# A change to a kernel

A Trainium2 kernel in Tile for eight cores. Each change is traced through the code before it is run; then its result is given, and at the end why.

## The inputs

From the reference program:

~~~python
kernel_name = 'mk_macaron_d1_jaxref_r8_c119d0'
~~~

The reference program's inputs, by name, type and shape, before any split over the cores:

~~~text
L0_attn_hidden_states: bfloat16 [4, 512, 256]
L0_attn_wq_a: bfloat16 [256, 64]
L0_attn_q_a_norm_w: bfloat16 [64]
L0_attn_wq_b: bfloat16 [64, 2048]
L0_attn_wkv_a: bfloat16 [256, 128]
L0_attn_kv_a_norm_w: bfloat16 [64]
L0_attn_wkv_b: bfloat16 [64, 2048]
L0_attn_wo: bfloat16 [1024, 256]
L0_ffn_gate_kernel: bfloat16 [256, 8]
L0_ffn_w0_kernel: bfloat16 [8, 256, 512]
L0_ffn_w1_kernel: bfloat16 [8, 256, 512]
L0_ffn_wo_kernel: bfloat16 [8, 512, 256]
~~~

## The kernel

This version passes the check below. Parts that the changes do not touch are left out, as marked.

~~~python
import contextlib
import functools
import math
import ml_dtypes
import numpy as np
import concourse.bass as bass
from concourse import mybir
from concourse.libnrt import (
    PhysicalAddress,
    get_dma_mask_from_physical,
    logical_to_physical_core_id,
)
P = 128
BF = mybir.dt.bfloat16
F32 = mybir.dt.float32
I32 = mybir.dt.int32
ACT = mybir.ActivationFunctionType
ALU = mybir.AluOpType
NE, EMB, MLP, NH, T = 8, 256, 512, 16, 256
NP = NH // 2
SCALE = 128 ** -0.5
KVW = 512 + 130
CAP = 64
ALL = [list(range(8))]
def input_shard_spec():
    return {"L0_attn_hidden_states": (("core_a", "core_b"), "hbm", None)}
def _rope_tables():
    dim, seq, base, factor, orig = 64, 512, 10000.0, 40.0, 512
    def mscale(scale, m):
        return 1.0 if scale <= 1 else 0.1 * m * math.log(scale) + 1.0
    ex = np.arange(0, dim, 2, dtype=np.float64) / dim
    extra = 1.0 / base**ex
    inter = 1.0 / (factor * base**ex)
    def corr(n):
        return dim * math.log(orig / (n * 2 * math.pi)) / (2 * math.log(base))
    low = max(math.floor(corr(32.0)), 0)
    high = min(math.ceil(corr(1.0)), dim - 1)
    if low == high:
        high = high + 0.001
    ramp = np.clip((np.arange(dim // 2, dtype=np.float64) - low) / (high - low), 0.0, 1.0)
    mask = 1.0 - ramp
    inv = inter * (1.0 - mask) + extra * mask
    fr = np.outer(np.arange(seq, dtype=np.float64), inv)
    emb = np.concatenate([fr, fr], axis=-1)
    msc = mscale(factor, 0.707) / mscale(factor, 0.0)
    return (np.cos(emb) * msc).astype(np.float32), (np.sin(emb) * msc).astype(np.float32)
@functools.cache
def _phys(logical, node):
    return logical_to_physical_core_id(logical, node, trn_type="TRN2")
def kernel(tc, ins, outs):
    nc = tc.nc
    V, S, G, PE, SP = nc.vector, nc.scalar, nc.gpsimd, nc.tensor, nc.sync
    ET = mybir.EngineType
# ... lines 54 to 79 left out
    ):
        peer = ap_.tile([P, KVW], BF, name="peer")
        gat = ap_.tile([P, 8, 2, EMB], BF, name="gat")
        dwarm = wp.tile([P, 512], BF, name="dwarm")
# ... lines 84 to 89 left out
        x_sb = ap_.tile([P, 2, EMB], BF, name="x_sb")
        cst = wp.tile([P, 320], BF, name="cst")
        idb, tri, iota = cst[:, 0:128], cst[:, 128:256], cst[:, 256:320]
        SP.dma_start(out=x_sb[:, 0, :], in_=x_in[0, 0:P])
        wg16 = wp.tile([P, 2, NE], BF, name="wg16")
        S.dma_start(out=x_sb[:, 1, :], in_=x_in[0, P:T])
        S.dma_start(out=cst[:], in_=cst_d[:, :])
        wgf = wp.tile([P, 2, 2, NE], F32, name="wgf")
        ones = wp.tile([P, P], BF, name="ones")
        idf = wp.tile([P, P], F32, name="idf")
        G.memset(ones[:], 1.0)
        w0 = [wp.tile([P, 2, MLP], BF, name=f"w0_{e}") for e in range(NE)]
        w1 = [wp.tile([P, 2, MLP], BF, name=f"w1_{e}") for e in range(NE)]
        wo = [wp.tile([P, 4, EMB], BF, name=f"wo_{e}") for e in range(NE)]
        def load_expert(e):
            SP.dma_start(out=w0[e][:], in_=ins["L0_ffn_w0_kernel"][e].rearrange("(k p) m -> p k m", p=P))
            SP.dma_start(out=w1[e][:], in_=ins["L0_ffn_w1_kernel"][e].rearrange("(k p) m -> p k m", p=P))
            SP.dma_start(out=wo[e][:], in_=ins["L0_ffn_wo_kernel"][e].rearrange("(k p) m -> p k m", p=P))
        wqn = wp.tile([64, NH, 64], BF, name="wqn")
        wqp = wp.tile([64, NH, 64], BF, name="wqp")
        wkn = wp.tile([64, NH, 64], BF, name="wkn")
        wvn = wp.tile([64, NH, 64], BF, name="wvn")
        wao = wp.tile([P, NP, EMB], BF, name="wao")
        wa = wp.tile([P, 2, 256], BF, name="wa")
        nw = wp.tile([P, 2], BF, name="nw")
        ktab = wp.tile([P, 2, 2, 64], F32, name="ktab")
        qtab = wp.tile([P, 2, T], F32, name="qtab")
# ... lines 117 to 131 left out
        SP.dma_start(out=nw[0:64, 1:2], in_=ins["L0_attn_kv_a_norm_w"][:].unsqueeze(1))
        SP.dma_start(out=nw[64:128, 1:2], in_=ins["L0_attn_kv_a_norm_w"][:].unsqueeze(1))
        SP.dma_start(out=ktab[:], in_=ktab_d[bass.ds(half, 1)].rearrange("o p t c d -> (o p) t c d"))
        SP.dma_start(out=qtab[:], in_=qtab_d[bass.ds(half, 1)].rearrange("o p c d -> (o p) c d"))
        SP.dma_start(out=wao[:], in_=ins["L0_attn_wo"].rearrange("(q r) n -> r q n", r=P))
        mhalf = wp.tile([P, 2], F32, name="mhalf")
        eps5 = wp.tile([P, 1], F32, name="eps5")
        dum = wp.tile([P, 8], F32, name="dum")
        kc = wp.tile([P, 2], BF, name="kc")
        G.memset(kc[:, 0:1], 4.0)
        G.memset(kc[:, 1:2], 128.0)
        G.memset(mhalf[:], -0.5)
        V.memset(dum[:], 0.0)
        def table(func, dep):
            S.activation(out=dum[0:1, 0:1], in_=dep, func=func)
        def rsqrt_pool(dst, var, eps):
            ve = wk.tile(list(var.shape), F32, name="ve")
            V.tensor_scalar(out=ve[:], in0=var, scalar1=eps, scalar2=None, op0=ALU.add)
            G.tensor_tensor(out=dst, in0=ve[:], in1=mhalf[:, 0:var.shape[1]], op=ALU.pow)
        def rsqrt_act(dst, var, eps):
            ln = wk.tile(list(var.shape), F32, name="lnv")
            S.activation(out=ln[:], in_=var, func=ACT.Ln, bias=eps[:])
            S.activation(out=dst, in_=ln[:], func=ACT.Exp, scale=-0.5)
        def warm(n, cols=512):
            t = ps.tile([P, 512], F32, name="h")
            for _ in range(n):
                PE.matmul(out=t[:, 0:cols], lhsT=dwarm[:, 0:128], rhs=dwarm[:, 0:cols], start=True, stop=True)
        def ln_stats(src):
            st = wk.tile([P, 6], F32, name="bnst")
            mv = wk.tile([P, 2], F32, name="mv")
            V.bn_stats(out=st[:], in_=src)
            V.bn_aggr(out=mv[:], in_=st[:])
            return mv
        fsl = ap_.tile([P, 2, T], BF, name="fsl")
        fit = ap_.tile([P, 4, T], BF, name="fit")
        fs = ap_.tile([P, 32], F32, name="fs")
        class Ffn:
            def __init__(self, src, tag, final):
                self.src, self.tag, self.final = src, tag, final
                self.acc = [src[:, t, :] for t in range(2)]
                def pair(shape, dt, name):
                    return [ap_.tile(shape, dt, name=f"{name}{tag}{t}") for t in range(2)]
                self.xTT = ap_.tile([P, 2, 2, P], BF, name="xT" + tag)
# ... lines 175 to 183 left out
                self.itp = [ap_.tile([P, 4, P], BF, name=f"itp{e}") if final is not None and tag == "b" else None for e in range(NE)]
                self.yp[0] = [wk.tile([P, EMB], BF, name=f"yp{t}") for t in range(2)]
                for t in range(2):
                    G.memset(self.yp[0][t][64 * t:64 * t + 64], 0.0)
            def stats(self, t):
                mv = ln_stats(self.src[:, t, :])
                rstd = wk.tile([P, 2], F32, name="rstd")
                rsqrt_pool(rstd[:, 0:1], mv[:, 1:2], 1e-5)
                self.mv[t] = mv, rstd
            def rhalf(self, t):
                rstd = self.mv[t][1]
                G.tensor_scalar(out=rstd[:, 1:2], in0=rstd[:, 0:1], scalar1=-0.5, scalar2=None, op0=ALU.mult)
            def norm(self, t):
                mv, rstd = self.mv[t]
                V.tensor_scalar(out=self.xh[t][:], in0=self.src[:, t, :], scalar1=mv[:, 0:1], scalar2=rstd[:, 0:1],
                                op0=ALU.subtract, op1=ALU.mult)
            def flip(self, t, cp=None, big=False):
                pT = ps.tile([P, 2, P], BF, name="h") if big else pm.tile([P, 2, P], BF, name="m")
                for k in range(2):
                    PE.transpose(out=pT[:, k, :], in_=self.xh[t][:, k * P:(k + 1) * P], identity=idb)
                (cp or V.tensor_copy)(out=self.xT[t], in_=pT[:])
            def gate_t(self, t, cp):
                pT = pm.tile([P, 2, P], self.src.dtype, name="m")
                for k in range(2):
                    PE.transpose(out=pT[:, k, :], in_=self.src[:, t, k * P:(k + 1) * P], identity=idb if self.src.dtype == BF else idf[:])
                cp(out=self.gT[t][:], in_=pT[:])
            def gate_mm(self, t):
                lgp = self.gt[t] = pm.tile([P, NE], F32, name="m")
                for k in range(2):
                    PE.matmul(out=lgp[:], lhsT=self.gT[t][:, k, :], rhs=wgf[:, t, k, :], start=(k == 0), stop=(k == 1))
            def gate_a(self, t):
                m8 = wk.tile([P, 8], F32, name="m8")
                V.max(out=m8[:], in_=self.gt[t][:])
                self.gt[t] = self.gt[t], m8
            def gate_b(self, t, th=True):
                lg, m8 = self.gt[t]
                V.tensor_scalar(out=self.mkb[t][:], in0=lg[:], scalar1=m8[:, 1:2], scalar2=0.25, op0=ALU.is_ge, op1=ALU.mult)
                self.lgm = getattr(self, "lgm", {})
                lgs = wk.tile([P, NE], F32, name="lgs")
                V.tensor_copy(out=lgs[:], in_=lg[:])
                self.lgm[t] = lgs, m8
                if th:
                    self.gate_th(t)
            def gate_th(self, t):
                lg, m8 = self.lgm[t]
                rstd = self.mv[t][1]
                nb = wk.tile([P, 1], F32, name="nb")
                V.tensor_scalar(out=nb[:], in0=m8[:, 0:1], scalar1=m8[:, 1:2], scalar2=rstd[:, 1:2], op0=ALU.add, op1=ALU.mult)
                self.th[t] = wk.tile([P, NE], F32, name="th")
                S.activation(out=self.th[t][:], in_=lg[:], func=ACT.Tanh, bias=nb[:], scale=rstd[:, 0:1])
            def gate_p(self, t):
                pos = pm.tile([P, NE], F32, name="m")
                PE.matmul(out=pos[:], lhsT=tri, rhs=self.mkb[t][:], start=True, stop=True)
                self.gt[t] = pos
            def gate_c(self, t):
                pos = self.gt[t]
                pm_ = wk.tile([P, NE], BF, name="posm")
                V.scalar_tensor_tensor(out=pm_[:], in0=self.mkb[t][:], scalar=-128.0, in1=pos[:], op0=ALU.mult, op1=ALU.add)
                self.gt[t] = pm_
            def gate_w(self, t):
                V.scalar_tensor_tensor(out=self.cw[t][:], in0=self.th[t][:], scalar=1.0, in1=self.mkb[t][:], op0=ALU.add, op1=ALU.mult)
            def gate_d(self, t):
                V.tensor_tensor(out=self.oh[t][:], in0=iota.unsqueeze(1).to_broadcast([P, NE, CAP]),
                                in1=self.gt[t][:].unsqueeze(2).to_broadcast([P, NE, CAP]), op=ALU.is_equal)
            def gate_e(self, t):
                G.tensor_tensor(out=self.ohw[t][:], in0=self.oh[t][:],
                                in1=self.cw[t][:].unsqueeze(2).to_broadcast([P, NE, CAP]), op=ALU.mult)
            def flip_oh(self, t):
                pT = pm.tile([P, 4, P], BF, name="m")
                for p in range(4):
                    PE.transpose(out=pT[:, p, :], in_=self.ohw[t][:, 2 * p:2 * p + 2, :].rearrange("p a b -> p (a b)"), identity=idb)
                V.tensor_copy(out=self.ohwT[t][:], in_=pT[:])
            def _hid(self, key, e, rhs, mid=None):
                for w, wt in enumerate((w0[e], w1[e])):
                    hp = ps.tile([P, 4, P], F32, name="h")
# ... lines 259 to 262 left out
                    if w == 0:
                        sl = self.sl = wk.tile([P, 4, P], BF, name="sl")
# ... lines 265 to 267 left out
                self.h1[key] = hp, sl
            def hid(self, e, t, mid=None):
                self._hid((e, t), e, lambda k: self.xT[t][:, k, :], mid)
            def mul(self, *key):
                hp, sl = self.h1.pop(key)
                it = self.its[key] = wk.tile([P, 4, P], BF, name="it")
                V.tensor_tensor(out=it[:], in0=hp[:], in1=sl[:], op=ALU.mult)
            def proj(self, *key):
                it = self.its.pop(key)
                if key not in self.ys:
                    self.ys[key] = pm.tile([P, EMB], F32, name="m")
                y = self.ys[key]
                for m in range(4):
                    PE.matmul(out=y[:], lhsT=it[:, m, :], rhs=wo[key[0]][:, m, :], start=(m == 0), stop=(m == 3))
            def add(self, e, t):
                y = self.ys.pop((e, t))
                dst = wk.tile([P, EMB], F32, name="accs")
                col = e ^ t
                V.scalar_tensor_tensor(out=dst[:], in0=y[:], scalar=self.cw[t][:, col:col + 1], in1=self.acc[t],
                                       op0=ALU.mult, op1=ALU.add)
                self.acc[t] = dst[:]
            def gather(self, p):
                xg = pm.tile([P, 2, 2, P], F32, name="m")
                first = 1 if p == 0 else 0
                for t in range(2):
                    for k in range(2):
                        for i in range(first, 2):
                            off = (i ^ t) * CAP
                            PE.matmul(out=xg[:, i, k, off:off + CAP], lhsT=self.xh[t][:, k * P:(k + 1) * P],
                                      rhs=self.oh[t][:, 2 * p + (i ^ t), :], start=True, stop=True)
                x = self.xg[p] = wk.tile([P, 2, 2, P], BF, name="xgs")
                S.copy(out=x[:, first:2], in_=xg[:, first:2])
            def shid(self, e):
                p, i = e // 2, e % 2
                self._hid((e,), e, lambda k: self.xg[p][:, i, k, :])
            def gatherh(self, p, t):
                xg = pm.tile([P, 2, 2, CAP], F32, name="m")
                first = 1 if p == 0 else 0
                for k in range(2):
                    for i in range(first, 2):
                        PE.matmul(out=xg[:, i, k, :], lhsT=self.xh[t][:, k * P:(k + 1) * P],
                                  rhs=self.oh[t][:, 2 * p + (i ^ t), :], start=True, stop=True)
                x = self.xg[p, t] = wk.tile([P, 2, 2, CAP], BF, name="xgh")
                S.copy(out=x[:, first:2], in_=xg[:, first:2])
            def flowh(self, e, t):
                p, i = e // 2, e % 2
                hp = ps.tile([P, 2, 4, CAP], F32, name="h")
                for w, wt in enumerate((w0[e], w1[e])):
                    for m in range(4):
                        for k in range(2):
                            PE.matmul(out=hp[:, w, m, :], lhsT=wt[:, k, m * P:(m + 1) * P], rhs=self.xg[p, t][:, i, k, :],
                                      start=(k == 0), stop=(k == 1))
                sl = wk.tile([P, 4, CAP], BF, name="slh")
                S.activation(out=sl[:], in_=hp[:, 0], func=ACT.Silu)
                self.h1[e, t, "h"] = hp, sl
            def mulh(self, e, t):
                hp, sl = self.h1.pop((e, t, "h"))
                if (e,) not in self.its:
                    self.its[e,] = self.itp[e]
                off = (e % 2 ^ t) * CAP
                V.tensor_tensor(out=self.its[e,][:, :, off:off + CAP], in0=hp[:, 1], in1=sl[:], op=ALU.mult)
            def yout(self, e):
                p, i = e // 2, e % 2
                y = self.ys.pop((e,))
                if i == 0:
                    self.yp[p] = [wk.tile([P, EMB], BF, name=f"yp{t}") for t in range(2)]
                yp = self.yp[p]
                cp = S.copy if e == 7 or self.tag == "b" else V.tensor_copy
                cp(out=yp[1 - i][64:128], in_=y[64:128])
                cp(out=yp[i][0:64], in_=y[0:64])
            def scatter(self, p):
                if p == 0:
                    self.sx = pm.tile([P, 2, EMB], F32, name="m")
                for t in range(2):
                    PE.matmul(out=self.sx[:, t, :], lhsT=self.ohwT[t][:, p, :], rhs=self.yp[p][t][:],
                              start=(p == 0 and t == 0), stop=(p == 3), skip_group_check=True)
            def finish(self, t):
                V.tensor_tensor(out=self.final[:, t, :], in0=self.sx[:, t, :], in1=self.acc[t], op=ALU.add)
            def flag(self, bad=None):
                fl = pm.tile([1, 48], F32, name="m")
                n = 14
                for lo, t, c0, c1 in ((0, 0, 1, 8), (7, 1, 2, 8), (13, 1, 0, 1)):
                    PE.matmul(out=fl[:, lo:lo + c1 - c0], lhsT=kc[:, 0:1], rhs=self.mkb[t][:, c0:c1], start=True, stop=True)
                if bad is not None:
                    n = 46
                    PE.matmul(out=fl[:, 14:46], lhsT=kc[:, 1:2], rhs=bad, start=True, stop=True)
                fi = ap_.tile([1, 1], I32, name="flag" + self.tag)
                V.tensor_reduce(out=fi[:], in_=fl[:, 0:n], axis=mybir.AxisListType.X, op=ALU.max)
                return fi
            def dense(self, experts, clear, hp=None):
                hp = hp or [[ps.tile([P, 2, T], F32, name="h") for _ in range(2)] for _ in range(2)]
                for e in experts:
                    for w, wt in enumerate((w0[e], w1[e])):
                        for m in range(4):
                            for k in range(2):
                                PE.matmul(out=hp[m // 2][w][:, m % 2, :].rearrange("p (t c) -> p t c", t=2),
                                          lhsT=wt[:, k, m * P:(m + 1) * P], rhs=self.xTT[:, :, k, :], start=(k == 0), stop=(k == 1))
                    for j in range(2):
                        S.activation(out=fsl[:], in_=hp[j][0][:], func=ACT.Silu)
                        V.tensor_tensor(out=fit[:, 2 * j:2 * j + 2, :], in0=hp[j][1][:], in1=fsl[:], op=ALU.mult)
                    for t in range(2):
                        y = hp[t][0][:, 0, :]
                        for m in range(4):
                            PE.matmul(out=y, lhsT=fit[:, m, t * P:(t + 1) * P], rhs=wo[e][:, m, :], start=(m == 0), stop=(m == 3))
                        col = e ^ t
                        V.scalar_tensor_tensor(out=self.acc[t], in0=y, scalar=self.cw[t][:, col:col + 1], in1=self.acc[t],
                                               op0=ALU.mult, op1=ALU.add)
                if clear:
                    V.memset(self.sx[:], 0.0)
                    for t in range(2):
                        V.memset(self.ohwT[t][:], 0.0)
# ... lines 379 to 399 left out
            def sum_sx(self, t):
                dst = wk.tile([P, EMB], F32, name="accs")
                V.tensor_tensor(out=dst[:], in0=self.sx[:, t, :], in1=self.acc[t], op=ALU.add)
                self.acc[t] = dst[:]
            def add_fin(self, e, t):
                col = e ^ t
                V.scalar_tensor_tensor(out=self.final[:, t, :], in0=self.ys.pop((e, t))[:], scalar=self.cw[t][:, col:col + 1],
                                       in1=self.acc[t], op0=ALU.mult, op1=ALU.add)
            def sparse(self, hooks):
                def flow(e):
                    self.shid(e)
                    self.mul(e)
                def down(e):
                    self.proj(e)
                    self.yout(e)
                def hook(k):
                    for fn in hooks.get(k, ()):
                        fn()
                self.gather(1)
                flow(1)
                hook(1)
                flow(2)
                hook(2)
                down(1)
                flow(3)
                hook(3)
                self.gather(2)
                self.scatter(0)
                down(2)
                flow(4)
                hook(4)
                down(3)
                flow(5)
                hook(5)
                self.gather(3)
                self.scatter(1)
                down(4)
                flow(6)
                hook(6)
                down(5)
                flow(7)
                self.scatter(2)
                hook(7)
                down(6)
                down(7)
                hook(8)
                self.scatter(3)
        qsc = wp.tile([64, 1], F32, name="qsc")
        ksc = wp.tile([P, 2], F32, name="ksc")
        vsc = wp.tile([P, 1], F32, name="vsc")
        WB = wp.tile([64, NH, 32, 2], BF, name="WB")
        WkBD = wp.tile([P, NP, 128], BF, name="WkBD")
        WvBD = wp.tile([P, NP, 128], BF, name="WvBD")
        WqT = wp.tile([P, NP, 64], BF, name="WqT")
        WS = wp.tile([64, NP, 128], BF, name="WS")
        Wvo = wp.tile([P, NP, EMB], BF, name="Wvo")
        def prep_pool():
            G.memset(eps5[:], 1e-5)
            G.memset(WkBD[:], 0.0)
            G.memset(WvBD[:], 0.0)
            G.memset(ksc[:], 1.0)
        def prep_sc():
            G.tensor_scalar(out=qsc[:], in0=nw[0:64, 0:1], scalar1=8.0 * SCALE, scalar2=None, op0=ALU.mult)
            G.tensor_scalar(out=vsc[:], in0=nw[:, 1:2], scalar1=8.0, scalar2=None, op0=ALU.mult)
            G.tensor_scalar(out=ksc[64:128, 0:1], in0=nw[64:128, 1:2], scalar1=8.0, scalar2=None, op0=ALU.mult)
            G.tensor_scalar(out=ksc[0:64, 1:2], in0=nw[0:64, 1:2], scalar1=8.0, scalar2=None, op0=ALU.mult)
        def prep_wa():
            raw = wa[:, :, 128:192].rearrange("p k (j o) -> p k j o", o=2)
            rot = wa[:, :, 192:256].rearrange("p k (j o) -> p k j o", o=2)
            G.tensor_scalar(out=rot[:, :, :, 0], in0=raw[:, :, :, 1], scalar1=-1.0, scalar2=None, op0=ALU.mult)
            G.tensor_copy(out=rot[:, :, :, 1], in_=raw[:, :, :, 0])
        def prep_wb():
            qpe = wqp[:].rearrange("r h (j o) -> r h j o", o=2)
            G.tensor_scalar(out=WB[:, :, :, 0], in0=qpe[:, :, :, 1], scalar1=-1.0, scalar2=None, op0=ALU.mult)
            G.tensor_copy(out=WB[:, :, :, 1], in_=qpe[:, :, :, 0])
        def prep_flip(src):
            tq = ps.tile([P, NP, 64], BF, name="h")
            for q in range(NP):
                PE.transpose(out=tq[:, q, :], in_=src[:, 2 * q:2 * q + 2, :].rearrange("r h d -> r (h d)"), identity=idb[0:64, 0:64])
            return tq
        def prep_bd(tq, dst, swap, cps):
            cps[0](out=dst[0:64, :, swap:swap + 64], in_=tq[0:64])
            cps[1](out=dst[64:128, :, 64 - swap:128 - swap], in_=tq[64:128])
        def prep_ws(g):
            mp = ps.tile([64, 4, 128], F32, name="h")
            for q in range(4):
                PE.matmul(out=mp[:, q, :], lhsT=WqT[:, g * 4 + q, :], rhs=WkBD[:, g * 4 + q, :], start=True, stop=True)
            S.copy(out=WS[:, g * 4:g * 4 + 4, :], in_=mp[:])
        def prep_wvo(g, act):
            vp = ps.tile([P, 2, EMB], F32, name="h")
            for q in range(2):
                PE.matmul(out=vp[:, q, :], lhsT=WvBD[:, g * 2 + q, :], rhs=wao[:, g * 2 + q, :], start=True, stop=True)
            if act:
                S.activation(out=Wvo[:, g * 2:g * 2 + 2, :], in_=vp[:], func=ACT.Copy, scale=vsc[:])
            else:
                V.tensor_scalar(out=Wvo[:, g * 2:g * 2 + 2, :], in0=vp[:], scalar1=vsc[:], scalar2=None, op0=ALU.mult)
        table(ACT.Silu, dum[0:1, 1:2])
        x1 = ap_.tile([P, 2, EMB], F32, name="x1")
        f1 = Ffn(x_sb, "a", x1)
# ... lines 499 to 505 left out
        wsum = pm.tile([P, NE], F32, name="m")
# ... lines 507 to 509 left out
        V.scalar_tensor_tensor(out=wgf[:, 0], in0=wsum[:].unsqueeze(1).to_broadcast([P, 2, NE]), scalar=-1.0 / EMB, in1=wg16[:],
                               op0=ALU.mult, op1=ALU.add)
# ... lines 512 to 521 left out
        f1.hid(0, 0, mid=lambda: (f1.gate_b(0), f1.gate_p(0)))
# ... lines 523 to 535 left out
        G.tensor_copy(out=idf[:], in_=idb)
# ... lines 537 to 540 left out
        x2T = ap_.tile([P, 2, 2, P], BF, name="x2T")
        mine = ap_.tile([P, KVW], BF, name="mine")
        cm = mine[:, 512:642].rearrange("p (t c) -> p t c", t=2)
        keyT = mine[:, 0:512].rearrange("p (h k) -> p h k", h=2)
        qcp = ap_.tile([P, 2, 64], BF, name="qcp")
        kcat = ap_.tile([P, 2, 192], BF, name="kcat")
        kAB = ap_.tile([P, 2, 2, 64], F32, name="kAB")
        qlT = ap_.tile([64, 2, P], BF, name="qlT")
        ssq = ap_.tile([P, 2, 2], F32, name="ssq")
        rst = ap_.tile([P, 2, 2], F32, name="rst")
        junk = ap_.tile([P, 2, 2, 64], F32, name="junk")
        xc = ap_.tile([P, 2, EMB], BF, name="xc")
        lats, latp, mv2, rs2, st2, epq, lnv = {}, {}, {}, {}, {}, {}, {}
        G.memset(cm[:, :, 64:65], 1.0)
        def lat_aggr(t):
            mv2[t] = mv = wk.tile([P, 2], F32, name="mv")
            V.bn_aggr(out=mv[:], in_=st2[t][:])
            rs2[t] = wk.tile([P, 1], F32, name="rs2")
            rsqrt_pool(rs2[t][:], mv[:, 1:2], 1e-5)
            epq[t] = wk.tile([P, 1], F32, name="epq")
            G.tensor_scalar(out=epq[t][:], in0=mv[:, 1:2], scalar1=1e-5, scalar2=64e-6, op0=ALU.add, op1=ALU.mult)
        def lat_center(t):
            V.tensor_scalar(out=xc[:, t, :], in0=x1[:, t, :], scalar1=mv2[t][:, 0:1], scalar2=None, op0=ALU.subtract)
        def lat_stats(t):
            st2[t] = wk.tile([P, 6], F32, name="bnst")
            V.bn_stats(out=st2[t][:], in_=x1[:, t, :])
        def lat_flip(t):
            pT = pm.tile([P, 2, P], BF, name="m")
            for k in range(2):
                PE.transpose(out=pT[:, k, :], in_=xc[:, t, k * P:(k + 1) * P], identity=idb)
            V.tensor_copy(out=x2T[:, t], in_=pT[:])
        def lat_mm(t):
            lq = lats[t] = pm.tile([P, P], F32, name="m")
            lp = latp[t] = ps.tile([P, 2, 64], F32, name="h")
            for k in range(2):
                PE.matmul(out=lq[:], lhsT=x2T[:, t, k, :], rhs=wa[:, k, 0:128], start=(k == 0), stop=(k == 1))
            for k in range(2):
                PE.matmul(out=lp[:].rearrange("p c d -> p (c d)"), lhsT=x2T[:, t, k, :], rhs=wa[:, k, 128:256], start=(k == 0), stop=(k == 1))
        def lat_sq(t):
            for i in range(2):
                S.activation(out=junk[:, t, i], in_=lats[t][:, i * 64:i * 64 + 64], func=ACT.Square, accum_out=ssq[:, t, i:i + 1])
        def lat_ln(t):
            lnv[t] = wk.tile([P, 2], F32, name="lnv")
            S.activation(out=lnv[t][:], in_=ssq[:, t, :], func=ACT.Ln, bias=epq[t][:])
        def lat_exp(t):
            S.activation(out=rst[:, t, :], in_=lnv[t][:], func=ACT.Exp, scale=-0.5)
        def lat_pe(t):
            V.scalar_tensor_tensor(out=kAB[:, t], in0=latp[t][:], scalar=rs2[t][:], in1=ktab[:, t], op0=ALU.mult, op1=ALU.mult)
        def lat_pa(t):
            V.tensor_tensor(out=kcat[:, t, :].rearrange("p (a d) -> p a d", d=64)[:, 0:3:2, :],
                            in0=kAB[:, t, 0:1, :].to_broadcast([P, 2, 64]), in1=kAB[:, t, 1:2, :].to_broadcast([P, 2, 64]), op=ALU.add)
        def lat_scale_q(t):
            S.activation(out=qcp[:, t, :], in_=lats[t][:, 0:64], func=ACT.Copy, scale=rst[:, t, 0:1])
        def lat_scale_k(t):
            V.tensor_scalar(out=kcat[:, t, 64:128], in0=lats[t][:, 64:128], scalar1=rst[:, t, 1:2], scalar2=None, op0=ALU.mult)
        def lat_cm(t):
            S.copy(out=cm[:, t, 0:64], in_=kcat[:, t, 64:128])
        def lat_k(t, act):
            kT = pm.tile([P, 2, P], BF, name="m")
            PE.transpose(out=kT[:, 0, :], in_=kcat[:, t, 0:128], identity=idb)
            PE.transpose(out=kT[:, 1, :], in_=kcat[:, t, 64:192], identity=idb)
            for h in range(2):
                dst = keyT[:, h, t * P:(t + 1) * P]
                if act:
                    S.activation(out=dst, in_=kT[:, h, :], func=ACT.Copy, scale=ksc[:, h:h + 1])
                else:
                    V.tensor_scalar(out=dst, in0=kT[:, h, :], scalar1=ksc[:, h:h + 1], scalar2=None, op0=ALU.mult)
        def lat_q(t):
            qT = pm.tile([64, P], BF, name="m")
            PE.transpose(out=qT[:], in_=qcp[:, t, :], identity=idb)
            S.activation(out=qlT[:, t, :], in_=qT[:], func=ACT.Copy, scale=qsc[:])
        def guard1():
            rv1 = nc.values_load(fl1[0:1, 0:1], engines=[ET.PE, ET.Activation, ET.DVE])
            for lo, hi in ((1, 5), (5, 8)):
                with tc.If(rv1 > CAP, preferred_fallthrough_block=False):
                    f1.dense(range(lo, hi), hi == 8)
        fl = {}
        def flips(**kw):
            for k, w in kw.items():
                fl[k] = prep_flip(w)
        hooks1 = {
            1: [lambda: f1.proj(0, 0), lambda: f1.flip_oh(0), lambda: f1.proj(0, 1)],
            2: [lambda: f1.add(0, 0), lambda: f1.flip_oh(1)],
            3: [lambda: f1.add(0, 1)],
            8: [lambda: flips(q=wqn, k=wkn)],
        }
        prep_wa()
        prep_wb()
        f1.sparse(hooks1)
        S.copy(out=WqT[:], in_=fl["q"][:])
        prep_bd(fl["k"], WkBD, 64, (S.copy, S.copy))
        guard1()
        f1.finish(0)
        f1.finish(1)
        flips(v=wvn)
        lat_stats(0)
        lat_stats(1)
        qt = ap_.tile([P, 2, 2, NP, P], BF, name="qt")
        ex = {}
        ctxT = [ap_.tile([P, NP, P], BF, name=f"ctxT{t}") for t in range(2)]
        rcs = ap_.tile([P, 8, 4], F32, name="rcs")
        rcl = ap_.tile([P, 32], F32, name="rcl")
        bad = ap_.tile([P, 32], BF, name="bad")
        x2 = ap_.tile([P, 2, EMB], F32, name="x2")
        ctxn = {}
        def qprep(u, add_eng, cp_act=False):
            t, g = u // 4, u % 4
            rb = pm.tile([P, 2, 2, P], F32, name="m")
            sp_ = pm.tile([P, 2, P], F32, name="m")
            for p in range(2):
                q = 2 * g + p
                PE.matmul(out=rb[:, p, 0, :], lhsT=wqp[:, 2 * q:2 * q + 2, :].rearrange("r h d -> r (h d)"), rhs=qlT[:, t, :], start=True, stop=True)
                PE.matmul(out=rb[:, p, 1, :], lhsT=WB[:, 2 * q:2 * q + 2].rearrange("r h j o -> r (h j o)"), rhs=qlT[:, t, :], start=True, stop=True)
            for p in range(2):
                PE.matmul(out=sp_[:, p, :], lhsT=WS[:, 2 * g + p, :], rhs=qlT[:, t, :], start=True, stop=True)
            tt = wk.tile([P, 2, 2, P], BF, name="tt")
            V.tensor_tensor(out=tt[:], in0=rb[:], in1=qtab[:, :, t * P:(t + 1) * P].unsqueeze(1).to_broadcast([P, 2, 2, P]), op=ALU.mult)
            gs = slice(2 * g, 2 * g + 2)
            cp = S.copy if cp_act else V.tensor_copy
            cp(out=qt[0:64, t, 1, gs, :], in_=sp_[0:64])
            cp(out=qt[64:128, t, 0, gs, :], in_=sp_[64:128])
            add_eng.tensor_tensor(out=qt[64:128, t, 1, gs, :], in0=tt[64:128, :, 0, :], in1=tt[64:128, :, 1, :], op=ALU.add)
            add_eng.tensor_tensor(out=qt[0:64, t, 0, gs, :], in0=tt[0:64, :, 0, :], in1=tt[0:64, :, 1, :], op=ALU.add)
        def score(u, s, kv):
            t, g = u // 4, u % 4
            x = ex[u, s] = wk.tile([P, 2, 2, 2, P], BF, name=f"ex{s}")
            for kt in range(2):
                sc = ps.tile([P, 2, 2, P], F32, name="h")
                for h in range(2):
                    PE.matmul(out=sc[:, h], lhsT=kv[:, h * T + kt * P:h * T + (kt + 1) * P],
                              rhs=qt[:, t, h, 2 * g:2 * g + 2, :], start=True, stop=True)
                S.activation(out=x[:, kt], in_=sc[:], func=ACT.Exp)
        def ctx(u):
            cx = pm.tile([P, 2, 2, 65], F32, name="m")
# ... lines 675 to 683 left out
            cn = ctxn[u] = wk.tile([P, 2, 2, 64], BF, name="ctxn")
            V.tensor_tensor(out=cn[:], in0=cx[:, :, :, 0:64], in1=rc.to_broadcast([P, 2, 2, 64]), op=ALU.mult)
        def flipc(u, cp=V.tensor_copy, big=False):
            t, g = u // 4, u % 4
            cT = ps.tile([P, 2, P], BF, name="h") if big else pm.tile([P, 2, P], BF, name="m")
            for p in range(2):
                PE.transpose(out=cT[:, p, :], in_=ctxn[u][:, p].rearrange("p h d -> p (h d)"), identity=idb)
            cp(out=ctxT[t][:, 2 * g:2 * g + 2, :], in_=cT[:])
        aos = {}
        def wvo(t, g0, g1):
            if g0 == 0:
                aos[t] = ps.tile([P, EMB], F32, name="h") if t else pm.tile([P, EMB], F32, name="m")
            for q in range(2 * g0, 2 * g1):
                PE.matmul(out=aos[t][:], lhsT=ctxT[t][:, q, :], rhs=Wvo[:, q, :], start=(q == 0), stop=(q == NP - 1))
            if g1 == 4:
                V.tensor_tensor(out=x2[:, t, :], in0=aos[t][:], in1=x1[:, t, :], op=ALU.add)
        def exact_attention(sc, tp):
            fx = fsl[:].rearrange("p a (b c) -> p (a b) c", c=P)
            fxT = fit[:, 0:2, :].rearrange("p a (b c) -> p (a b) c", c=P)
            fc = ap_.tile([P, 2, 64], BF, name="fc")
            fm = ap_.tile([P, 2], F32, name="fm")
            for t in range(2):
                for q in range(NP):
# ... lines 707 to 723 left out
                    V.tensor_copy(out=ctxT[t][:, q, :], in_=tp[:, 0, :])
                for q in range(NP):
                    PE.matmul(out=sc[:, 1, :], lhsT=ctxT[t][:, q, :], rhs=Wvo[:, q, :], start=(q == 0), stop=(q == NP - 1))
                V.tensor_tensor(out=x2[:, t, :], in0=sc[:, 1, :], in1=x1[:, t, :], op=ALU.add)
        S.preload_act_table_set("natural_log_exp_and_others")
        prep_ws(0)
        lat_aggr(0)
        lat_aggr(1)
        lat_center(0)
        lat_center(1)
        lat_flip(0)
        lat_flip(1)
        prep_bd(fl["v"], WvBD, 0, (V.tensor_copy, V.tensor_copy))
        lat_mm(0)
        lat_mm(1)
        prep_sc()
        lat_sq(0)
        lat_pe(0)
        lat_ln(0)
        lat_pa(0)
        lat_exp(0)
        lat_scale_q(0)
        lat_pe(1)
        lat_scale_k(0)
        lat_sq(1)
        lat_pa(1)
        prep_wvo(0, False)
        lat_q(0)
        prep_ws(1)
        lat_ln(1)
        lat_exp(1)
        lat_scale_k(1)
        lat_k(0, False)
        qprep(0, V, True)
        lat_scale_q(1)
        lat_k(1, True)
# ... lines 760 to 768 left out
        cc.wait_inc(rv_kv, 16, acquire=[peer[:]])
        qprep(1, V)
        score(0, 0, mine)
        lat_q(1)
        prep_wvo(1, True)
        qprep(2, G)
        score(1, 0, mine)
        prep_wvo(2, True)
        score(0, 1, peer)
        qprep(3, V)
        prep_wvo(3, True)
        fin = gat[:, 0]
        f2 = Ffn(x2, "b", fin)
# ... lines 782 to 815 left out
        f2.hid(0, 0, mid=lambda: (wvo(1, 2, 4), f2.gatherh(0, 0), f2.gatherh(1, 0)))
# ... lines 817 to 838 left out
        f2.mulh(3, 0)
        f2.flowh(4, 0)
        f2.gatherh(0, 1)
        f2.gatherh(1, 1)
        f2.flowh(5, 0)
        f2.mulh(4, 0)
        f2.flip_oh(0)
        f2.gate_th(1)
        f2.flowh(1, 1)
        f2.mulh(5, 0)
        f2.gate_w(1)
        f2.gate_e(1)
        f2.mulh(1, 1)
        f2.flowh(6, 0)
        f2.proj(1)
        f2.yout(1)
        f2.mulh(6, 0)
        f2.flowh(2, 1)
        f2.flip(1)
        f2.flowh(7, 0)
        f2.mulh(2, 1)
        f2.add(0, 0)
        f2.gatherh(2, 1)
        f2.flowh(3, 1)
        f2.mulh(7, 0)
        f2.proj(2)
        f2.mulh(3, 1)
        f2.yout(2)
        rflat = rcs[:].rearrange("p a b -> p (a b)")
        G.tensor_scalar(out=rcl[:], in0=rflat, scalar1=1e-20, scalar2=1e20, op0=ALU.max, op1=ALU.min)
        V.tensor_tensor(out=bad[:], in0=rcl[:], in1=rflat, op=ALU.not_equal)
        f2.flip_oh(1)
        f2.flowh(4, 1)
        f2.proj(3)
        f2.mulh(4, 1)
        f2.yout(3)
# ... lines 875 to 892 left out
        f2.hid(0, 1, mid=lambda: f2.proj(7))
# ... lines 894 to 902 left out
        with ok.Else():
            f2.acc = accs
            hp = [[ps.tile([P, 2, T], F32, name="h"), ps.tile([P, 2, T], F32, name="h")],
                  [ps.tile([P, 2, T], F32, name="h"), pm.tile([P, 2, T], F32, name="m")]]
            sc = hp[0][0]
            tp = pm.tile([P, 4, P], BF, name="m")
# ... lines 909 to 935 left out
        S.dma_start(out=ov[:, :, 1], in_=gat[:, :, 1, :])
~~~

## The check

Each version is built for the chip and then run in the instruction-level simulator with its race detector on. The run must end, and the outputs must be finite and agree with the reference within bounds. A version can fail by a data race, a semaphore race, a deadlock, NaN or inf, wrong values, a read of memory that it has not written, or a refusal by the build. The simulator fills memory that was never written with NaN and refuses most reads of bytes that still belong to an earlier tile. Tile gives a tile its slot at its first write; tiles of one tag take their slots in the order in which the code first writes them, while other ready work may be reordered; a deadlock over slots is found when the kernel is built. The race detector takes semaphore waits and drains, with what follows from them, as order. Queue order serves between TensorE's matmuls and transposes, except in the row-tile case below; on another engine it does not order a compute instruction's write after an earlier compute instruction's read, whatever the distance. It also counts as data races, when nothing orders them, two engines on one PSUM bank and 32-partition quadrant, reads included; two matmuls from different row tiles of one tiling mode into one bank and quadrant; and two Pool instructions in which different Q7 cores both read or both write the same 16 partitions, the cores being counted from each operand's start partition. A wait on an engine's compute instruction covers its earlier compute instructions. Most reads of SBUF or PSUM bytes last written under another tensor's name are refused, padding included.

## Change 1, to the kernel above

~~~diff
--- before.py
+++ after.py
@@ -22,6 +22,7 @@
 KVW = 512 + 130
 CAP = 64
 ALL = [list(range(8))]
+EXPSET = "natural_log_exp_and_others"
 def input_shard_spec():
     return {"L0_attn_hidden_states": (("core_a", "core_b"), "hbm", None)}
 def _rope_tables():
@@ -110,7 +111,8 @@
         wkn = wp.tile([64, NH, 64], BF, name="wkn")
         wvn = wp.tile([64, NH, 64], BF, name="wvn")
         wao = wp.tile([P, NP, EMB], BF, name="wao")
-        wa = wp.tile([P, 2, 256], BF, name="wa")
+        wa = wp.tile([P, 2, 192], BF, name="wa")
+        wac = wp.tile([P, 2, 256], BF, name="wac")
         nw = wp.tile([P, 2], BF, name="nw")
         ktab = wp.tile([P, 2, 2, 64], F32, name="ktab")
         qtab = wp.tile([P, 2, T], F32, name="qtab")
@@ -136,6 +138,7 @@
         SP.dma_start(out=wao[:], in_=ins["L0_attn_wo"].rearrange("(q r) n -> r q n", r=P))
         mhalf = wp.tile([P, 2], F32, name="mhalf")
         eps5 = wp.tile([P, 1], F32, name="eps5")
+        nmu = wp.tile([P, 2], F32, name="nmu")
         dum = wp.tile([P, 8], F32, name="dum")
         kc = wp.tile([P, 2], BF, name="kc")
         G.memset(kc[:, 0:1], 4.0)
@@ -326,15 +329,16 @@
                     self.its[e,] = self.itp[e]
                 off = (e % 2 ^ t) * CAP
                 V.tensor_tensor(out=self.its[e,][:, :, off:off + CAP], in0=hp[:, 1], in1=sl[:], op=ALU.mult)
-            def yout(self, e):
+            def yout(self, e, cps=None):
                 p, i = e // 2, e % 2
                 y = self.ys.pop((e,))
                 if i == 0:
                     self.yp[p] = [wk.tile([P, EMB], BF, name=f"yp{t}") for t in range(2)]
                 yp = self.yp[p]
-                cp = S.copy if e == 7 or self.tag == "b" else V.tensor_copy
-                cp(out=yp[1 - i][64:128], in_=y[64:128])
-                cp(out=yp[i][0:64], in_=y[0:64])
+                cp = S.copy if self.tag == "b" else V.tensor_copy
+                c0, c1 = cps or (cp, cp)
+                c0(out=yp[1 - i][64:128], in_=y[64:128])
+                c1(out=yp[i][0:64], in_=y[0:64])
             def scatter(self, p):
                 if p == 0:
                     self.sx = pm.tile([P, 2, EMB], F32, name="m")
@@ -440,10 +444,6 @@
                 flow(7)
                 self.scatter(2)
                 hook(7)
-                down(6)
-                down(7)
-                hook(8)
-                self.scatter(3)
         qsc = wp.tile([64, 1], F32, name="qsc")
         ksc = wp.tile([P, 2], F32, name="ksc")
         vsc = wp.tile([P, 1], F32, name="vsc")
@@ -455,6 +455,8 @@
         Wvo = wp.tile([P, NP, EMB], BF, name="Wvo")
         def prep_pool():
             G.memset(eps5[:], 1e-5)
+            for t in range(2):
+                G.tensor_scalar(out=nmu[:, t:t + 1], in0=f1.mv[t][0][:, 0:1], scalar1=-1.0, scalar2=None, op0=ALU.mult)
             G.memset(WkBD[:], 0.0)
             G.memset(WvBD[:], 0.0)
             G.memset(ksc[:], 1.0)
@@ -463,15 +465,23 @@
             G.tensor_scalar(out=vsc[:], in0=nw[:, 1:2], scalar1=8.0, scalar2=None, op0=ALU.mult)
             G.tensor_scalar(out=ksc[64:128, 0:1], in0=nw[64:128, 1:2], scalar1=8.0, scalar2=None, op0=ALU.mult)
             G.tensor_scalar(out=ksc[0:64, 1:2], in0=nw[0:64, 1:2], scalar1=8.0, scalar2=None, op0=ALU.mult)
-        def prep_wa():
-            raw = wa[:, :, 128:192].rearrange("p k (j o) -> p k j o", o=2)
-            rot = wa[:, :, 192:256].rearrange("p k (j o) -> p k j o", o=2)
+        def sum_wa():
+            ws = pm.tile([P, 192], F32, name="m")
+            for k in range(2):
+                PE.matmul(out=ws[:], lhsT=ones[:], rhs=wa[:, k, :], start=(k == 0), stop=(k == 1))
+            return ws
+        def prep_wa(ws):
+            V.scalar_tensor_tensor(out=wac[:, :, 0:192], in0=ws[:].unsqueeze(1).to_broadcast([P, 2, 192]), scalar=-1.0 / EMB,
+                                   in1=wa[:], op0=ALU.mult, op1=ALU.add)
+            raw = wac[:, :, 128:192].rearrange("p k (j o) -> p k j o", o=2)
+            rot = wac[:, :, 192:256].rearrange("p k (j o) -> p k j o", o=2)
             G.tensor_scalar(out=rot[:, :, :, 0], in0=raw[:, :, :, 1], scalar1=-1.0, scalar2=None, op0=ALU.mult)
             G.tensor_copy(out=rot[:, :, :, 1], in_=raw[:, :, :, 0])
-        def prep_wb():
+        def prep_wb(h0, h1):
             qpe = wqp[:].rearrange("r h (j o) -> r h j o", o=2)
-            G.tensor_scalar(out=WB[:, :, :, 0], in0=qpe[:, :, :, 1], scalar1=-1.0, scalar2=None, op0=ALU.mult)
-            G.tensor_copy(out=WB[:, :, :, 1], in_=qpe[:, :, :, 0])
+            hs = slice(h0, h1)
+            G.tensor_scalar(out=WB[:, hs, :, 0], in0=qpe[:, hs, :, 1], scalar1=-1.0, scalar2=None, op0=ALU.mult)
+            G.tensor_copy(out=WB[:, hs, :, 1], in_=qpe[:, hs, :, 0])
         def prep_flip(src):
             tq = ps.tile([P, NP, 64], BF, name="h")
             for q in range(NP):
@@ -480,11 +490,15 @@
         def prep_bd(tq, dst, swap, cps):
             cps[0](out=dst[0:64, :, swap:swap + 64], in_=tq[0:64])
             cps[1](out=dst[64:128, :, 64 - swap:128 - swap], in_=tq[64:128])
-        def prep_ws(g):
-            mp = ps.tile([64, 4, 128], F32, name="h")
+        wsp = {}
+        def prep_ws(g, evac=True):
+            mp = wsp[g] = ps.tile([64, 4, 128], F32, name="h")
             for q in range(4):
                 PE.matmul(out=mp[:, q, :], lhsT=WqT[:, g * 4 + q, :], rhs=WkBD[:, g * 4 + q, :], start=True, stop=True)
-            S.copy(out=WS[:, g * 4:g * 4 + 4, :], in_=mp[:])
+            if evac:
+                WSc(g)
+        def WSc(g):
+            S.copy(out=WS[:, g * 4:g * 4 + 4, :], in_=wsp[g][:])
         def prep_wvo(g, act):
             vp = ps.tile([P, 2, EMB], F32, name="h")
             for q in range(2):
@@ -550,51 +564,54 @@
         rst = ap_.tile([P, 2, 2], F32, name="rst")
         junk = ap_.tile([P, 2, 2, 64], F32, name="junk")
         xc = ap_.tile([P, 2, EMB], BF, name="xc")
-        lats, latp, mv2, rs2, st2, epq, lnv = {}, {}, {}, {}, {}, {}, {}
+        lats, latp, st2, lnv = {}, {}, {}, {}
         G.memset(cm[:, :, 64:65], 1.0)
+        ve2 = ap_.tile([P, 2], F32, name="ve2")
+        rs2 = ap_.tile([P, 2], F32, name="rs2")
+        epq = ap_.tile([P, 2], F32, name="epq")
         def lat_aggr(t):
-            mv2[t] = mv = wk.tile([P, 2], F32, name="mv")
+            mv = wk.tile([P, 2], F32, name="mv")
             V.bn_aggr(out=mv[:], in_=st2[t][:])
-            rs2[t] = wk.tile([P, 1], F32, name="rs2")
-            rsqrt_pool(rs2[t][:], mv[:, 1:2], 1e-5)
-            epq[t] = wk.tile([P, 1], F32, name="epq")
-            G.tensor_scalar(out=epq[t][:], in0=mv[:, 1:2], scalar1=1e-5, scalar2=64e-6, op0=ALU.add, op1=ALU.mult)
+            V.tensor_scalar(out=ve2[:, t:t + 1], in0=mv[:, 1:2], scalar1=1e-5, scalar2=None, op0=ALU.add)
+        def lat_rs():
+            G.tensor_tensor(out=rs2[:], in0=ve2[:], in1=mhalf[:], op=ALU.pow)
+            V.tensor_scalar(out=epq[:], in0=ve2[:], scalar1=64e-6, scalar2=None, op0=ALU.mult)
         def lat_center(t):
-            V.tensor_scalar(out=xc[:, t, :], in0=x1[:, t, :], scalar1=mv2[t][:, 0:1], scalar2=None, op0=ALU.subtract)
+            S.activation(out=xc[:, t, :], in_=x1[:, t, :], func=ACT.Identity, bias=nmu[:, t:t + 1])
         def lat_stats(t):
             st2[t] = wk.tile([P, 6], F32, name="bnst")
             V.bn_stats(out=st2[t][:], in_=x1[:, t, :])
-        def lat_flip(t):
+        def lat_flip(t, cp):
             pT = pm.tile([P, 2, P], BF, name="m")
             for k in range(2):
                 PE.transpose(out=pT[:, k, :], in_=xc[:, t, k * P:(k + 1) * P], identity=idb)
-            V.tensor_copy(out=x2T[:, t], in_=pT[:])
+            cp(out=x2T[:, t], in_=pT[:])
         def lat_mm(t):
             lq = lats[t] = pm.tile([P, P], F32, name="m")
             lp = latp[t] = ps.tile([P, 2, 64], F32, name="h")
             for k in range(2):
-                PE.matmul(out=lq[:], lhsT=x2T[:, t, k, :], rhs=wa[:, k, 0:128], start=(k == 0), stop=(k == 1))
+                PE.matmul(out=lq[:], lhsT=x2T[:, t, k, :], rhs=wac[:, k, 0:128], start=(k == 0), stop=(k == 1))
             for k in range(2):
-                PE.matmul(out=lp[:].rearrange("p c d -> p (c d)"), lhsT=x2T[:, t, k, :], rhs=wa[:, k, 128:256], start=(k == 0), stop=(k == 1))
+                PE.matmul(out=lp[:].rearrange("p c d -> p (c d)"), lhsT=x2T[:, t, k, :], rhs=wac[:, k, 128:256], start=(k == 0), stop=(k == 1))
         def lat_sq(t):
             for i in range(2):
                 S.activation(out=junk[:, t, i], in_=lats[t][:, i * 64:i * 64 + 64], func=ACT.Square, accum_out=ssq[:, t, i:i + 1])
         def lat_ln(t):
             lnv[t] = wk.tile([P, 2], F32, name="lnv")
-            S.activation(out=lnv[t][:], in_=ssq[:, t, :], func=ACT.Ln, bias=epq[t][:])
+            S.activation(out=lnv[t][:], in_=ssq[:, t, :], func=ACT.Ln, bias=epq[:, t:t + 1])
         def lat_exp(t):
             S.activation(out=rst[:, t, :], in_=lnv[t][:], func=ACT.Exp, scale=-0.5)
         def lat_pe(t):
-            V.scalar_tensor_tensor(out=kAB[:, t], in0=latp[t][:], scalar=rs2[t][:], in1=ktab[:, t], op0=ALU.mult, op1=ALU.mult)
+            V.scalar_tensor_tensor(out=kAB[:, t], in0=latp[t][:], scalar=rs2[:, t:t + 1], in1=ktab[:, t], op0=ALU.mult, op1=ALU.mult)
         def lat_pa(t):
             V.tensor_tensor(out=kcat[:, t, :].rearrange("p (a d) -> p a d", d=64)[:, 0:3:2, :],
                             in0=kAB[:, t, 0:1, :].to_broadcast([P, 2, 64]), in1=kAB[:, t, 1:2, :].to_broadcast([P, 2, 64]), op=ALU.add)
         def lat_scale_q(t):
-            S.activation(out=qcp[:, t, :], in_=lats[t][:, 0:64], func=ACT.Copy, scale=rst[:, t, 0:1])
+            V.tensor_scalar(out=qcp[:, t, :], in0=lats[t][:, 0:64], scalar1=rst[:, t, 0:1], scalar2=None, op0=ALU.mult)
         def lat_scale_k(t):
             V.tensor_scalar(out=kcat[:, t, 64:128], in0=lats[t][:, 64:128], scalar1=rst[:, t, 1:2], scalar2=None, op0=ALU.mult)
         def lat_cm(t):
-            S.copy(out=cm[:, t, 0:64], in_=kcat[:, t, 64:128])
+            G.tensor_copy(out=cm[:, t, 0:64], in_=kcat[:, t, 64:128])
         def lat_k(t, act):
             kT = pm.tile([P, 2, P], BF, name="m")
             PE.transpose(out=kT[:, 0, :], in_=kcat[:, t, 0:128], identity=idb)
@@ -614,6 +631,7 @@
             for lo, hi in ((1, 5), (5, 8)):
                 with tc.If(rv1 > CAP, preferred_fallthrough_block=False):
                     f1.dense(range(lo, hi), hi == 8)
+                    S.preload_act_table_set(EXPSET)
         fl = {}
         def flips(**kw):
             for k, w in kw.items():
@@ -622,17 +640,25 @@
             1: [lambda: f1.proj(0, 0), lambda: f1.flip_oh(0), lambda: f1.proj(0, 1)],
             2: [lambda: f1.add(0, 0), lambda: f1.flip_oh(1)],
             3: [lambda: f1.add(0, 1)],
-            8: [lambda: flips(q=wqn, k=wkn)],
         }
-        prep_wa()
-        prep_wb()
         f1.sparse(hooks1)
+        S.preload_act_table_set(EXPSET)
+        f1.proj(6)
+        wsm = sum_wa()
+        f1.proj(7)
+        f1.yout(6, (S.copy, S.copy))
+        prep_wa(wsm)
+        f1.yout(7, (V.tensor_copy, S.copy))
+        flips(q=wqn)
+        f1.scatter(3)
+        guard1()
         S.copy(out=WqT[:], in_=fl["q"][:])
-        prep_bd(fl["k"], WkBD, 64, (S.copy, S.copy))
-        guard1()
         f1.finish(0)
         f1.finish(1)
-        flips(v=wvn)
+        lat_center(0)
+        lat_center(1)
+        prep_wb(0, 4)
+        flips(k=wkn)
         lat_stats(0)
         lat_stats(1)
         qt = ap_.tile([P, 2, 2, NP, P], BF, name="qt")
@@ -725,38 +751,41 @@
                 for q in range(NP):
                     PE.matmul(out=sc[:, 1, :], lhsT=ctxT[t][:, q, :], rhs=Wvo[:, q, :], start=(q == 0), stop=(q == NP - 1))
                 V.tensor_tensor(out=x2[:, t, :], in0=sc[:, 1, :], in1=x1[:, t, :], op=ALU.add)
-        S.preload_act_table_set("natural_log_exp_and_others")
-        prep_ws(0)
+        lat_flip(0, S.copy)
         lat_aggr(0)
         lat_aggr(1)
-        lat_center(0)
-        lat_center(1)
-        lat_flip(0)
-        lat_flip(1)
-        prep_bd(fl["v"], WvBD, 0, (V.tensor_copy, V.tensor_copy))
+        lat_rs()
+        lat_flip(1, V.tensor_copy)
+        warm(1)
+        prep_bd(fl["k"], WkBD, 64, (S.copy, V.tensor_copy))
         lat_mm(0)
         lat_mm(1)
+        prep_ws(0, False)
         prep_sc()
+        prep_wb(4, 16)
         lat_sq(0)
+        lat_sq(1)
         lat_pe(0)
+        lat_pa(0)
         lat_ln(0)
-        lat_pa(0)
+        lat_ln(1)
         lat_exp(0)
+        lat_exp(1)
+        lat_pe(1)
+        lat_pa(1)
+        WSc(0)
+        flips(v=wvn)
+        warm(1)
         lat_scale_q(0)
-        lat_pe(1)
         lat_scale_k(0)
-        lat_sq(1)
-        lat_pa(1)
-        prep_wvo(0, False)
+        lat_scale_q(1)
+        lat_scale_k(1)
         lat_q(0)
+        lat_k(0, False)
+        lat_k(1, True)
+        qprep(0, V, True)
         prep_ws(1)
-        lat_ln(1)
-        lat_exp(1)
-        lat_scale_k(1)
-        lat_k(0, False)
-        qprep(0, V, True)
-        lat_scale_q(1)
-        lat_k(1, True)
+        prep_bd(fl["v"], WvBD, 0, (V.tensor_copy, V.tensor_copy))
         lat_cm(0)
         lat_cm(1)
         for arm in tc.SwitchCoreId([ET.Pool], n=512):
@@ -770,6 +799,7 @@
         qprep(1, V)
         score(0, 0, mine)
         lat_q(1)
+        prep_wvo(0, False)
         prep_wvo(1, True)
         qprep(2, G)
         score(1, 0, mine)
@@ -842,28 +872,28 @@
         f2.gatherh(1, 1)
         f2.flowh(5, 0)
         f2.mulh(4, 0)
-        f2.flip_oh(0)
-        f2.gate_th(1)
         f2.flowh(1, 1)
         f2.mulh(5, 0)
-        f2.gate_w(1)
-        f2.gate_e(1)
+        f2.flip_oh(0)
+        f2.flowh(6, 0)
         f2.mulh(1, 1)
-        f2.flowh(6, 0)
+        f2.gate_th(1)
+        f2.gatherh(2, 1)
+        f2.flowh(2, 1)
         f2.proj(1)
         f2.yout(1)
         f2.mulh(6, 0)
-        f2.flowh(2, 1)
-        f2.flip(1)
+        f2.gate_w(1)
+        f2.gate_e(1)
         f2.flowh(7, 0)
         f2.mulh(2, 1)
-        f2.add(0, 0)
-        f2.gatherh(2, 1)
+        f2.flip(1)
         f2.flowh(3, 1)
         f2.mulh(7, 0)
         f2.proj(2)
         f2.mulh(3, 1)
         f2.yout(2)
+        f2.add(0, 0)
         rflat = rcs[:].rearrange("p a b -> p (a b)")
         G.tensor_scalar(out=rcl[:], in0=rflat, scalar1=1e-20, scalar2=1e20, op0=ALU.max, op1=ALU.min)
         V.tensor_tensor(out=bad[:], in0=rcl[:], in1=rflat, op=ALU.not_equal)
~~~

### Trace

1. The diff in order.
 - `EXPSET` names a table set.
 - `wa` shrinks to 192 columns; new `wac` [P,2,256] BF and `nmu` [P,2] F32.
 - `yout` takes `cps`. `sparse` loses `down(6)`, `down(7)`, `hook(8)`, `scatter(3)`, which move to the caller.
 - `prep_pool` writes `nmu` on Pool. `sum_wa` (tag "m") and `prep_wa(ws)` build `wac`. `prep_wb(h0, h1)` works on head ranges.
 - `prep_ws` may leave its "h" tile for `WSc`.
 - `mv2` and the per-t `rs2`/`epq` become `ve2`, `rs2`, `epq` [P,2] plus `lat_rs`. `lat_center` moves to ScalarE, `lat_scale_q` to VectorE, `lat_cm` to Pool.
 - `guard1` adds a preload and moves before the `WqT` copy.
 - Lat and prep calls are reordered. In f2, `flip_oh(0)`, `gate_th(1)`, `gate_w/e(1)`, `flip(1)`, `gatherh(2,1)`, `add(0,0)` move.

2. `wa` and `wac`. Does anything still need columns 192 to 255 of `wa`? In printed code the old `rot` was there and was read by `lat_mm` only, which now reads `wac[:, k, 0:128]` and `wac[:, k, 128:256]`. VectorE writes columns 0:192 of `wac` and Pool writes the even and odd columns of 192:256 from its raw part. All 256 are written before `lat_mm`. The load of `wa` is left out; the old code computed 192:256 itself, so a load of 0:192 fits the new tile.

3. Operands of `prep_wa`: in0 is PSUM `ws` [P,192], stride-0 over k; in1 is SBUF `wa`; output is SBUF. That is one PSUM tensor input, as the Trainium skill's PSUM page requires for VectorE. `ws` takes 768 bytes, within one bank.

4. Values. `nmu` is minus the mean of `f1.mv`, the statistics of `x_sb`, while `xc = x1 + nmu`. Is that the wrong mean for `x1`? Each `wac` column is `wa - colsum/256`, so it sums to zero over the 256 inputs, up to bf16 rounding. Any per-token constant c contributes c times zero, so (x1 - c) @ wac equals the properly centred product. The rotated columns are negated or plain copies, also centred. The variance in `ve2` comes from `bn_aggr` on `x1`, which is shift-free. `epq` is (var+1e-5)*64e-6, as before; `rs2` is `ve2` to the -0.5. The numbers agree apart from rounding of a nearby centre.

5. Who writes `nmu` before `lat_center`? `prep_pool`, whose call is left out. It needs `f1.mv[t]` filled by `stats`; that placement is unseen and nothing printed contradicts it. `ACT.Identity` with a [P,1] bias is a legal ACTIVATE.

6. Tail of `sparse`. For tag a: `proj(6)`, `sum_wa`, `proj(7)`, `yout(6)`, `prep_wa`, `yout(7)`, `flips(q)`, `scatter(3)`. `flow(7)` inside `sparse` fills `its[(7,)]`, and `its[(6,)]` dates from `flow(6)`. `yout(6)` has i=0 and creates `yp[3]`; `yout(7)` fills its other halves: `yp[1-1][64:128]` and `yp[1][0:64]`. Every half of both tiles is written: 6 writes `yp[1][64:128]` and `yp[0][0:64]`. Tag "m" may hold `sx`, y6, ws and y7 at once; releases of y6 and ws come from copies that do not wait on y7, so the count produces no cycle. VectorE and ScalarE split y7 at partition 64, different quadrants, and Tile orders same-bank pairs as well.

7. `guard1` and "h". Before, `WqT` and `WkBD` copies emptied the two flip tiles before the guard. Now `fl["q"]` is still unread in code order when `dense` asks for four "h" tiles (`hp` default). If "h" has exactly four slots, the fourth needs the release that follows `S.copy(out=WqT[:], in_=fl["q"][:])`, written after both If blocks. The pool line is left out; the passing guard shows at least four. Is that a certain cycle? The copy depends on the eight transposes only, not on the If, so it can be ordered ahead of the If. Should the If come first with the copy held behind it, only the copy could free the fourth slot, and the build would report a slot deadlock. The printed lines leave this as a real hazard, not a proven one.

8. Preload inside the If: it is ScalarE work, and ScalarE is in the `values_load` engines list. After `dense` ran Silu it restores the exp set; on the skipped path the earlier preload after `sparse` stands. The copies by ScalarE between are available in every set, per the Trainium skill's ScalarE page. `sx` is still complete before `dense` clears it, since `scatter(3)` precedes `guard1`, and `finish` follows.

9. Prep order. `prep_ws(0, False)` reads `WqT` (copied earlier) and `WkBD` (both halves by `prep_bd(fl["k"])`, zeros by Pool). "h" then holds latp0, latp1, wsp0: three; `fl["k"]` was released by `prep_bd`. `WSc(0)` precedes `qprep(0)`, which reads `WS` 0 and 1 and `WB` heads 0 to 3, all from `prep_wb(0, 4)`. `qprep(1)` needs heads 4 to 7, written by `prep_wb(4, 16)`; `qprep(2)` reads `WS` 4 and 5 from `prep_ws(1)`. `prep_bd(fl["v"])` precedes every `prep_wvo`, and `prep_wvo(0, False)` precedes `wvo`. The `fl["v"]` tile stays live from before `qprep(0)` to its copies; `prep_ws(1)` beside it makes two.

10. Pool neighbours. `lat_cm` copies [P,64] from `kcat` full-height; `nmu`, `rs2` and the rotation are full-height from partition 0, and `prep_wb` starts at partition 0 on 64. Same core, same partitions in each. The `ksc` slices in `prep_sc` are untouched. Cross-engine edges come from Tile.

11. f2. `proj(1)` needs `mulh(1,1)`, issued after `flowh(1,1)`: present. `gatherh(2,1)` uses `xh[1]` and `oh[1]`, not `flip(1)`; `flowh(2,1)` and `flowh(3,1)` read `xg[1,1]`. `flowh(7,0)` reads `xg[3,0]` and does not wait on `xg[2,1]`, so an "xgh" slot cannot form a ring. `gate_w(1)` follows `gate_th(1)`, then `gate_e(1)`, then `flip_oh(1)`. `add(0,0)` now frees its "m" slot later, but depends on `cw[0]`, `acc[0]` and the first `proj`, all earlier.

12. Weighing. The one place with a serious hazard is `fl["q"]` held over `guard1`: it would appear as a build deadlock if the If is placed before the ready copy and "h" has four slots. All data paths, values and operand rules close. The riskiest new access is `lat_center`'s use of the `x_sb` mean, closed by the zero column sums made in `prep_wa`. The forecast is a pass, with the slot deadlock as the leading alternative.

Verdict before the run: it passes the check (chance of passing: 64 in 100).

### Result

The version deadlocked.

~~~text
concourse.bass_interp.DeadlockException: Deadlock detected!
Tile h_712 (needed by I-711, BassTileConditionalBlock from kernel.py::632) is waiting for a slot of tag 'h' (without tag= or offset=, a tile's tag is its name) of pool 'ps' (bufs=4); only 1 of that tag's slots is held (by h_695), but this control-flow block can't start until as many are free as its body uses.
If the tiles on a line above must be live at the same time, raise bufs= for their tag or give some of them another tag.
Core 0, ins I-837, BassTileConditionalBlock from kernel.py::632 deadlocked waiting for instruction I-828, InstMatmult from kernel.py::375 to complete in instruction I-837
Core 0, ins I-837, BassTileConditionalBlock from kernel.py::632 deadlocked waiting for instruction I-803, InstMatmult from kernel.py::375 to complete in instruction I-837
Core 0, ins I-837, BassTileConditionalBlock from kernel.py::632 deadlocked waiting for instruction I-835, InstTensorScalarPtr from kernel.py::377 to complete in instruction I-837
Core 0, ins I-837, BassTileConditionalBlock from /opt
~~~

## Trying a fix

Step 7 found it: `h_695` is evidently `fl["q"]`, the one held slot of bufs=4, and `h_712` belongs to the `dense` body, which needs all four. `guard1()` moved above the `WqT` copy. The copy must free the slot before the guard.

~~~diff
--- before.py
+++ after.py
@@ -652,6 +652,6 @@
         flips(q=wqn)
         f1.scatter(3)
+        S.copy(out=WqT[:], in_=fl["q"][:])
         guard1()
-        S.copy(out=WqT[:], in_=fl["q"][:])
         f1.finish(0)
         f1.finish(1)
~~~

With the copy written before the guard, no unread "h" tile crosses either If block: the expert tiles are consumed by `mul`, and `flips(k=wkn)` comes later. The body can then take all four slots. The copy needs only the eight transposes, so it adds no ring. What remains is a fault hidden behind the build stop, in the preload inside the If, the reordered preparation or the second expert stage; recounting their slots shows none. Chance of passing: 84 in 100.

The patched version passed the check.

The run confirms that freeing the flip tile before `guard1()` cures the deadlock for the check, and no second fault showed; the patched version was not run on a chip. It gives up only the deferral of the `WqT` copy past the guard, so that copy can no longer be left until after the blocks. Writing `flips(q=wqn)` behind `guard1()`, next to its copy, is another place to mend, not tried.

## Why change 1 failed

The deciding rule comes from the message: a control-flow block starts only when as many slots of a tag are free as its body uses, less those that its own tiles already hold (here none of tag `h`). The scheduler did not lift the later-written copy over the blocks; the result shows this, and no printed rule promises either order. Before the change, the `WqT` copy and the `prep_bd` on `fl["k"]` both stood ahead of `guard1()`, so neither flip tile was held there.

On a chip. The build stops while the instructions are being ordered, so no program exists and nothing reaches a chip.

The trace in hindsight. Step 7 found the place and did the right count, then dropped it: "The copy depends on the eight transposes only, not on the If, so it can be ordered ahead of the If". The data dependence is right, but the reordering was assumed. The printed order was enough to distrust it: flip, `scatter(3)`, `guard1()`, then the copy. Step 7 also left the slot count open with "at least four" and called the hazard "not a proven one". It stated the contrast with the passing kernel, where both flip tiles are emptied before the guard, and did not act on it. Step 12 then ranked a pass above this.

The first run stopped in the build. The patched version passed with the rest of the change in place. Of the deciding steps, 4, on the centred weights, and 6, on the moved tail of `sparse`, hold.

To carry over. When a change moves the last use of a tile past a `tc.If` whose body takes slots of the same tag, add the slots of that tag still held when the block begins to those that its body takes, and compare the sum with `bufs`. Do not count on the scheduler to lift a later-written reader over the block.
